# A change to a kernel

A Trainium2 kernel in raw Bass. Each change is traced through the code before it is run; then its result is given, and at the end why.

## The inputs

From the reference program:

~~~python
kernel_name = 'mk_metaformer_d1_conv_nhwc128_2e5e94'
_drawn_inputs = setup_inputs
def setup_inputs(seed: int = 0):
    np.random.seed(seed)
    _w = jnp.asarray
    def _rec_inputs():
        import jax
        import jax.numpy as jnp
        _gk = jax.random.key(seed)
        x = -0.000125 + 0.9999 * jax.random.normal(jax.random.fold_in(_gk, 1), (16, 128, 128, 128), jnp.float32)
        return x
    x = _rec_inputs()
    def _L0_conv_setup():
        import jax, jax.numpy as jnp
        import numpy as np
        DIM = 128
        WS = 4
        NUM_HEADS = 4
        key = jax.random.key(seed)
        k1, k2, k3, k4 = jax.random.split(key, 4)
        x = jax.random.normal(k1, (16, 128, 128, DIM), dtype=jnp.float32)
        w_qkv = jax.random.normal(k2, (DIM, 3 * DIM), dtype=jnp.float32) * (1.0 / np.sqrt(DIM))
        w_proj = jax.random.normal(k3, (DIM, DIM), dtype=jnp.float32) * (1.0 / np.sqrt(DIM))
        b_proj = jax.random.normal(k4, (DIM,), dtype=jnp.float32) * 0.01
        return {'x': x, 'w_qkv': w_qkv, 'w_proj': w_proj, 'b_proj': b_proj}
    _L0_conv_all = _L0_conv_setup()
    _L0_conv_in = {k: v for k, v in _L0_conv_all.items() if k in ('w_qkv', 'w_proj', 'b_proj', )}
    del _L0_conv_all
    def _L0_ffn_setup():
        import jax, jax.numpy as jnp
        import numpy as np
        B, S, D, E, H, O, K = (512, 2048, 128, 64, 512, 128, 8)
        key = jax.random.key(seed)
        k0, k1, k2, k3 = jax.random.split(key, 4)
        x = jax.random.normal(k0, (B, S, D), dtype=jnp.float32)
        gate_w = jax.random.normal(k1, (E, D), dtype=jnp.float32) * (1.0 / np.sqrt(D))
        gate_b = jnp.zeros((E,), dtype=jnp.float32)
        weight1 = jax.random.uniform(k2, (E, D + 1, H), dtype=jnp.float32, minval=-1.0, maxval=1.0) * (1.0 / np.sqrt(D + 1))
        weight2 = jax.random.uniform(k3, (E, H + 1, O), dtype=jnp.float32, minval=-1.0, maxval=1.0) * (1.0 / np.sqrt(H + 1))
        return {'x': x, 'gate_w': gate_w, 'gate_b': gate_b, 'weight1': weight1, 'weight2': weight2}
    _L0_ffn_all = _L0_ffn_setup()
    _L0_ffn_in = {k: v for k, v in _L0_ffn_all.items() if k in ('gate_w', 'gate_b', 'weight1', 'weight2', )}
    del _L0_ffn_all
    return {
        "x": x,
        "L0_conv_w_qkv": _L0_conv_in["w_qkv"],
        "L0_conv_w_proj": _L0_conv_in["w_proj"],
        "L0_conv_b_proj": _L0_conv_in["b_proj"],
        "L0_ffn_gate_w": _L0_ffn_in["gate_w"],
        "L0_ffn_gate_b": _L0_ffn_in["gate_b"],
        "L0_ffn_weight1": _L0_ffn_in["weight1"],
        "L0_ffn_weight2": _L0_ffn_in["weight2"],
    }
def setup_inputs(seed=0):
    import zlib
    import numpy as np
    out = dict(_drawn_inputs(seed))
    spreads = {'L0_ffn_gate_b': (0.0, 0.1)}
    factors = {'L0_conv_b_proj': 5.889,
     'L0_ffn_gate_w': 8.0,
     'L0_ffn_weight1': 8.0,
     'L0_ffn_weight2': 8.0}
    for name, (base, spread) in spreads.items():
        noise = np.random.default_rng([zlib.crc32(name.encode()), seed]).standard_normal(out[name].shape)
        drawn = base * np.exp(spread * noise) if base else spread * noise
        out[name] = jnp.asarray(drawn.astype(out[name].dtype))
    for name, factor in factors.items():
        out[name] = (out[name] * factor).astype(out[name].dtype)
    return out
~~~

## The kernel

This version passes the check below. Parts that the changes do not touch are left out, as marked.

~~~python
from contextlib import ExitStack
import concourse.bass as bass
from concourse import mybir
F32 = mybir.dt.float32
BF16 = mybir.dt.bfloat16
U32 = mybir.dt.uint32
ALU = mybir.AluOpType
ACT = mybir.ActivationFunctionType
X = mybir.AxisListType.X
P = 128
MASKED = -1e30
XT, QKV, SC, SM, PT, PV, ADD, LN2, GATE = 1, 2, 3, 4, 5, 6, 7, 8, 9
def metaformer_layer(nc, x, w_qkv, w_proj, b_proj, gate_w, gate_b, weight1, weight2, out):
    B, HH, WW, C = x.shape
    E, _, HID = weight1.shape
    HEADS = 4
    HD = C // HEADS
    J = 4
    BT = P * J
    S = HH * WW
    NBLK = B * S // BT
    CH = 8
    NCH = NBLK // CH
    QCH = NCH // B
    G = BT // 32
    K8 = 8
    KEPT = 2 * K8 + 1
    PAIRS = B // 2
    NE = E // 8
    RING = 16
    SCALE = float(HD) ** -0.5
    assert C == P and E == 64 and HID == 4 * P and BT == 4 * WW and NBLK == CH * NCH
    x_blk = x.rearrange("b h w c -> (b h w) c").rearrange("(n p j) c -> n p (j c)", p=P, j=J)
    out_rows = out.rearrange("b h w c -> (b h w) c")
    out_blk = out_rows.rearrange("(n p j) c -> n p (j c)", p=P, j=J)
    expert_dram = nc.dram_tensor("expert_rows", (B, E, C), F32, kind="Internal").ap()
    ctx = ExitStack()
    with ctx:
        def sb(name, shape, dt=F32):
            return ctx.enter_context(nc.sbuf_tensor(name, shape, dt))
        def sem(name):
            return ctx.enter_context(nc.semaphore(name))
        arena_a = sb("arena_a", [P, 8192])
        arena_b = sb("arena_b", [P, 8192])
        arena_c = sb("arena_c", [P, 4096])
        arena_d = sb("arena_d", [P, 2176])
        xin = [arena_d[:, 512 * i:512 * i + 512] for i in range(4)]
        xt = [arena_a[:, 512 * i:512 * i + 512] for i in range(8)]
        kbd = [arena_a[:, 4096 + 2048 * i:6144 + 2048 * i] for i in range(2)]
# ... lines 50 to 57 left out
        gathered = arena_a[:, :].rearrange("p (n c) -> p n c", c=C)
        wsel = arena_b[:, :].rearrange("p (b n) -> p b n", b=PAIRS)
        onehot = arena_c[:, :].rearrange("p (n m) -> p n m", m=64)
        oT = [sb(f"oT{i}", [P, 512]) for i in range(2)]
        tn = [sb(f"tn{i}", [P, 512]) for i in range(2)]
        tnT = [sb(f"tnT{i}", [P, 512]) for i in range(2)]
        logits = sb("logits", [P, CH * 256])
        early = sb("early", [P, 1024])
        w_sb = sb("w_sb", [P, 3 * C])
# ... lines 67 to 90 left out
        i8 = sb("i8", [P, 8], U32)
        negm = sb("negm", [P, 1])
        kept_of_chunk = sb("kept_of_chunk", [P, NCH * KEPT])
        b1_in = sb("b1_in", [E, HID])
        b1T = sb("b1T", [P, J, E])
# ... lines 96 to 98 left out
        bank = [ctx.enter_context(nc.psum_tensor(f"bank{i}", [P, 512], F32)) for i in range(8)]
# ... lines 100 to 148 left out
        v8_ready = sem("v8_ready")
        i8_ready = sem("i8_ready")
        negm_ready = sem("negm_ready")
        early_copied = sem("early_copied")
        chunk_kept = sem("chunk_kept")
        chunk_summed = sem("chunk_summed")
        w1_loaded = [sem(f"w1_loaded{i}") for i in range(RING)]
        w2_loaded = [sem(f"w2_loaded{i}") for i in range(RING)]
        biases_loaded = sem("biases_loaded")
        def slots(eng, step):
            for n in range(2 * CH):
                step(n, n % CH, lambda k, n=n: 0 <= n - k < NBLK, None)
            with eng.Fori(0, NCH - 2) as c:
                for u in range(CH):
                    step(CH * c + (2 * CH + u), u, lambda k: True, c)
            for n in range(NBLK, NBLK + CH + 6):
                step(n, n % CH, lambda k, n=n: 0 <= n - k < NBLK, n // CH - 2)
        def wait_uses(eng, s, n, u, k, ring, per, more=0):
            b = n - k
            if isinstance(b, int):
                if b // ring + 1 + more > 0:
                    eng.wait_ge(s[b % ring], per * (b // ring + 1 + more))
            else:
                off = 2 * CH + u - k
                c8 = n - (2 * CH + u)
                eng.wait_ge(s[off % ring], c8 * (per // ring) + per * (off // ring + 1 + more))
        def after(eng, s, value):
            if not isinstance(value, int) or value > 0:
                eng.wait_ge(s, value)
        def grouped(ap):
            return ap.rearrange("p (a g w) -> p a g w", a=16, w=2)
        def windows(ap):
            return ap.rearrange("p (g a w) -> p a g w", a=16, w=2)
        main = nc.Block()
        with main as block:
            @block.sync
            def _(sp):
                sp.dma_start(w_sb[:, :], w_qkv).then_inc(consts_loaded, 16)
                sp.dma_start(wp_sb[:, :], w_proj).then_inc(consts_loaded, 16)
                sp.dma_start(bp_sb[:, :], b_proj.rearrange("(a c) -> a c", a=1).to_broadcast([P, C]))\
                  .then_inc(consts_loaded, 16)
                sp.dma_start(gw_in[:, :], gate_w).then_inc(consts_loaded, 16)
                for h in range(2):
                    sp.dma_start(gb2[64 * h:64 * h + 64, :], gate_b.rearrange("(e a) -> e a", a=1))\
                      .then_inc(consts_loaded, 16)
                for b in range(2):
                    sp.dma_start(xin[b], x_blk[b]).then_inc(x_loaded[b], 16)
                sp.dma_start(b1_in[:, :], weight1[:, C, :]).then_inc(biases_loaded, 16)
                for h in range(2):
                    sp.dma_start(b2_sb[64 * h:64 * h + 64, :], weight2[:, HID, :]).then_inc(biases_loaded, 16)
                sp.wait_ge(zeroed, 5)
                def step(n, u, has, chunk):
                    if has(-2):
                        if has(2):
                            sp.wait_ge(xb_ready, n - 2 + 1)
                        sp.dma_start(xin[(u + 2) % 4], x_blk[bass.ds(n + 2, 1)].rearrange("a p c -> (a p) c"))\
                          .then_inc(x_loaded[(u + 2) % 4], 16)
                    if has(LN2):
                        after(sp, t_ready, n - LN2 + 1)
                        sp.dma_start(out_blk[bass.ds(n - LN2, 1)].rearrange("a p c -> (a p) c"),
                                     xt[(u - LN2) % 8]).then_inc(stored[(u - LN2) % 8], 16)
                    if has(QKV):
                        i = (u - QKV) % 2
                        if has(QKV + 2):
                            sp.wait_ge(scored, n - QKV - 2 + 1)
                        after(sp, kT_ready, n - QKV + 1)
                        for h in range(HEADS):
                            sp.dma_start(kbd[i][32 * h:32 * h + 32, 512 * h:512 * h + 512],
                                         kT[i][32 * h:32 * h + 32, :]).then_inc(kbd_moved[i], 16)
                    if has(PT):
                        i = (u - PT) % 2
                        after(sp, pT_ready, n - PT + 1)
                        for g in range(4):
                            sp.dma_start(pbd[i][32 * g:32 * g + 32, 512 * g:512 * g + 512],
                                         pT[i][32 * g:32 * g + 32, :]).then_inc(pbd_moved[i], 16)
                for n in range(2 * CH):
                    step(n, n % CH, lambda k, n=n: 0 <= n - k < NBLK, None)
                with sp.Fori(0, NCH - 3) as c:
                    for u in range(CH):
                        step(CH * c + (2 * CH + u), u, lambda k: True, None)
                for n in range(NBLK - CH, NBLK + CH):
                    step(n, n % CH, lambda k, n=n: 0 <= n - k < NBLK, None)
                    e = n - (NBLK - CH)
                    sp.dma_start(w1r[:, e, :], weight1[e, 0:C, :]).then_inc(w1_loaded[e], 16)
                    sp.dma_start(w2r[:, e, :], weight2[e, 0:HID, :].rearrange("(p a) o -> p (a o)", a=J))\
                      .then_inc(w2_loaded[e], 16)
                for i in range(8):
                    sp.wait_ge(stored[i], 16 * (NBLK // 8))
            @block.gpsimd
            def _(pool):
                pool.memset(ident[:, :], 0.0).then_inc(ident_zero, 1)
                pool.memset(arena_a[:, 4096:8192], 0.0).then_inc(zeroed, 1)
                pool.memset(arena_b[:, 0:4096], 0.0).then_inc(zeroed, 1)
                pool.memset(eps8[:, 0:4], 1e-6).then_inc(consts_set, 1)
                pool.memset(eps8[:, 4:8], 1e-5).then_inc(consts_set, 1)
                pool.memset(minus_half[:, :], -0.5).then_inc(consts_set, 1)
                pool.wait_ge(ident_zero, 1)
                pool.affine_select(out=ident[:, :], in_=ident[:, :], compare_op=ALU.not_equal, fill=1.0,
                                   base=0, pattern=[[-1, P]], channel_multiplier=1).then_inc(consts_set, 1)
                pool.wait_ge(consts_set, 4)
                pool.wait_ge(consts_loaded, 96)
                def step(n, u, has, chunk):
                    ln1, ln2 = has(0), has(LN2)
                    lo, hi = (0 if ln1 else 4), (8 if ln2 else 4)
                    i = u % 2
                    if has(XT):
                        b = xt[(u - XT) % 8].rearrange("p (j c) -> p j c", j=J)
                        if has(XT + 8):
                            wait_uses(pool, stored, n, u, XT + 8, 8, 16)
                            pool.wait_ge(tn_ready, n - XT - 8 + 1)
                        pool.wait_ge(xn_ready, n - XT + 1)
                        pool.tensor_tensor(b, xin[(u - XT) % 4].rearrange("p (j c) -> p j c", j=J), bp_sb[:, :].unsqueeze(1).to_broadcast([P, J, C]), ALU.add)\
                            .then_inc(xb_ready, 1)
                    if ln1 or ln2:
                        pool.wait_ge(var_ready, n + 1)
                        if has(2):
                            pool.wait_ge(xn_ready, n - 2 + 1)
                        if has(LN2 + 2):
                            pool.wait_ge(tn_ready, n - LN2 - 2 + 1)
                        pool.tensor_tensor(rstd[i][:, lo:hi], vareps[i][:, lo:hi], minus_half[:, lo:hi], ALU.pow)\
                            .then_inc(rstd_ready, 1)
                    if has(SM):
                        k = (u - SM) % 2
                        b = pr[k].rearrange("p (a m) -> p a m", m=32)
                        if ln2:
                            pool.wait_ge(nmr_ready, n + 1)
                            if has(LN2 + 2):
                                pool.wait_ge(t_turned, n - LN2 - 2 + 1)
                        pool.wait_ge(rc_ready, n - SM + 1)
                        pool.tensor_tensor(b, b, rc[k][:, :].unsqueeze(2).to_broadcast([P, G, 32]), ALU.mult)\
                            .then_inc(p_normed, 1)
                    if ln2:
                        t = xt[(u - LN2) % 8]
                        k = (u - LN2) % 2
                        if not has(SM):
                            pool.wait_ge(nmr_ready, n + 1)
                            pool.wait_ge(t_turned, n - LN2 - 2 + 1)
                        for j in range(J):
                            ins = pool.tensor_scalar(tn[k][:, C * j:C * j + C], t[:, C * j:C * j + C],
                                                     rstd[i][:, 4 + j:5 + j], nmr[i][:, 4 + j:5 + j],
                                                     ALU.mult, ALU.add)
                        ins.then_inc(tn_ready, 1)
                slots(pool, step)
            @block.tensor
            def _(pe):
# ... lines 294 to 302 left out
                pe.wait_ge(zeroed, 5)
                def step(n, u, has, chunk):
                    if has(QKV):
                        i = (u - QKV) % 2
# ... lines 307 to 378 left out
            def _(act):
                act.wait_ge(consts_set, 4)
                nc.scalar.activation(early[:, 0:1], ident[:, 0:1], ACT.Exp).then_inc(exp_primed, 1)
                act.wait_ge(exp_primed, 1)
                act.sem_inc(chunk_summed, 1)
                act.wait_ge(gw_turned, 1)
                nc.scalar.activation(gwT[:, :], ps_t[:, 0:E], ACT.Copy).then_inc(gwT_ready, 1)
                act.wait_ge(gw_turned, 2)
                nc.scalar.activation(b1T[:, :, :], ps_x[:, 0:J * E].rearrange("p (a e) -> p a e", a=J), ACT.Copy)\
                    .then_inc(gwT_ready, 1)
                act.wait_ge(gwT_ready, 2)
                def step(n, u, has, chunk):
                    if has(GATE + 1):
                        k = (u - GATE - 1) % CH
                        if k == 0 and chunk is not None:
                            act.wait_ge(early_copied, chunk + 1)
                        if k == 4 and chunk is not None:
                            act.wait_ge(chunk_summed, chunk + 2)
                        act.wait_ge(gate_done, n - GATE - 1 + 1)
                        place = early if k < 4 else logits
                        nc.scalar.activation(place[:, 256 * k:256 * k + 256], ps_t[:, 0:256], ACT.Identity,
                                             bias=gb2[:, 0:1]).then_inc(l_ready, 1)
                    if has(QKV):
                        i = (u - QKV) % 2
                        act.wait_ge(k_done, n - QKV + 1)
                        if has(QKV + 2):
                            wait_uses(act, kbd_moved, n, u, QKV + 2, 2, 64)
                        nc.scalar.activation(kT[i], ps_k[:, :], ACT.Copy).then_inc(kT_ready, 1)
                    if has(XT):
                        act.wait_ge(x_turned, n - XT + 1)
                        if has(XT + 2):
                            act.wait_ge(v_done, n - XT - 2 + 1)
                        nc.scalar.activation(windows(xnT[(u - XT) % 2]), grouped(ps_x[:, :]), ACT.Copy)\
                            .then_inc(xnT_ready, 1)
                    if has(SM):
                        act.wait_ge(shifted, n - SM + 1)
                        b = pr[(u - SM) % 2]
                        nc.scalar.activation(b, b, ACT.Exp, scale=SCALE).then_inc(exp_done, 1)
                    if has(QKV):
                        i = (u - QKV) % 2
# ... lines 419 to 438 left out
                            act.wait_ge(pv_done, n - QKV - 4 + 1)
                        nc.scalar.activation(v[(u - QKV) % 4], ps_v[:, :], ACT.Copy).then_inc(v_ready, 1)
                    if has(0):
                        i = u % 2
                        act.wait_ge(nmr_ready, n + 1)
                        if has(2):
                            act.wait_ge(x_turned, n - 2 + 1)
                        for j in range(J):
                            ins = nc.scalar.activation(xn[i][:, C * j:C * j + C], xin[u % 4][:, C * j:C * j + C],
                                                       ACT.Identity, bias=nmr[i][:, j:j + 1],
                                                       scale=rstd[i][:, j:j + 1])
                        ins.then_inc(xn_ready, 1)
                    if u == 7 and has(GATE + 6):
                        act.wait_ge(l_ready, n - GATE - 3 + 1)
                        if chunk is not None:
                            act.wait_ge(chunk_summed, chunk + 2)
                        nc.scalar.activation(logits[:, 0:1024], early[:, :], ACT.Copy).then_inc(early_copied, 1)
                    if u == 5 and chunk is not None:
                        act.wait_ge(negm_ready, chunk + 1)
                        act.wait_ge(chunk_kept, chunk + 2)
                        act.wait_ge(chunk_summed, chunk + 1)
                        nc.scalar.activation(logits[:, :], logits[:, :], ACT.Exp, bias=negm[:, 0:1],
                                             accum_out=kept_of_chunk[:, bass.ds(KEPT * chunk + 2 * K8, 1)]).then_inc(chunk_summed, 1)
                slots(act, step)
            @block.vector
            def _(dve):
                dve.memset(mask_q[:, :].bitcast(U32), 0).then_inc(mask_zero, 1)
                dve.memset(mask_k[:, :].bitcast(U32), 0).then_inc(mask_zero, 1)
                dve.wait_ge(mask_zero, 2)
                for row in range(2):
                    dve.memset(mask_q[32 * row:32 * row + 1, row::2], 1.0).then_inc(zeroed, 1)
                dve.memset(mask_k[0:1, 1::2], MASKED)
                dve.memset(mask_k[32:33, 0::2], MASKED).then_inc(zeroed, 1)
                dve.memset(base[0:64, :], 0.0)
                dve.memset(base[64:128, :], 1.0).then_inc(base_ready, 1)
                dve.wait_ge(base_ready, 1)
                dve.sem_inc(chunk_kept, 1)
                dve.wait_ge(consts_set, 4)
                def step(n, u, has, chunk):
# ... lines 478 to 491 left out
                    if ln1 or ln2:
# ... lines 493 to 504 left out
                        after(dve, nmr_ready, n - 1)
                        dve.tensor_tensor(mean2[i][:, lo:hi], r[:, lo:hi, 1], r[:, lo:hi, 4], ALU.add)
                        dve.tensor_tensor(mdiff[:, lo:hi], r[:, lo:hi, 1], r[:, lo:hi, 4], ALU.subtract)\
                           .then_inc(mdiff_ready, 1)
                        dve.tensor_tensor(csum[:, lo:hi], r[:, lo:hi, 2], r[:, lo:hi, 5], ALU.add)\
                           .then_inc(csum_ready, 1)
                        dve.wait_ge(mdiff_ready, n + 1)
                        dve.scalar_tensor_tensor(out=mdiff2[:, lo:hi], in0=mdiff[:, lo:hi], scalar=C / 4.0,
                                                 in1=mdiff[:, lo:hi], op0=ALU.mult, op1=ALU.mult)\
                           .then_inc(mdiff2_ready, 1)
                        dve.wait_ge(csum_ready, n + 1)
                        dve.wait_ge(mdiff2_ready, n + 1)
                        dve.tensor_tensor(cvar[:, lo:hi], mdiff2[:, lo:hi], csum[:, lo:hi], ALU.add)\
                           .then_inc(cvar_ready, 1)
                        dve.wait_ge(cvar_ready, n + 1)
                        after(dve, rstd_ready, n - 1)
                        dve.scalar_tensor_tensor(out=vareps[i][:, lo:hi], in0=cvar[:, lo:hi], scalar=1.0 / C,
                                                 in1=eps8[:, lo:hi], op0=ALU.mult, op1=ALU.add)\
                           .then_inc(var_ready, 1)
                    if has(ADD):
                        dve.wait_ge(xb_ready, n - ADD + 1)
                        dve.wait_ge(y_done, n - ADD + 1)
                        b = xt[(u - ADD) % 8]
                        dve.tensor_tensor(b, ps_y[:, :], b, ALU.add).then_inc(t_ready, 1)
                    if has(PT):
                        k = (u - PT) % 2
# ... lines 531 to 535 left out
                    if has(SM):
                        k = (u - SM) % 2
                        dve.wait_ge(exp_done, n - SM + 1)
                        dve.tensor_reduce(sm[k][:, :], pr[k].rearrange("p (a m) -> p a m", m=32), X, ALU.add)\
                           .then_inc(sm_ready, 1)
                        dve.wait_ge(sm_ready, n - SM + 1)
                        if has(SM + 2):
                            dve.wait_ge(p_normed, n - SM - 2 + 1)
                        dve.reciprocal(rc[k][:, :], sm[k][:, :]).then_inc(rc_ready, 1)
                    if u == 1 and chunk is not None:
                        dve.wait_ge(l_ready, CH * chunk + CH)
                        dve.wait_ge(early_copied, chunk + 1)
                        dve.wait_ge(chunk_kept, chunk + 1)
                    if ln1 or ln2:
                        dve.wait_ge(rstd_ready, n + 1)
                        if has(2):
                            dve.wait_ge(xn_ready, n - 2 + 1)
                        if has(LN2 + 2):
                            dve.wait_ge(tn_ready, n - LN2 - 2 + 1)
                        dve.scalar_tensor_tensor(out=nmr[i][:, lo:hi], in0=mean2[i][:, lo:hi], scalar=-0.5,
                                                 in1=rstd[i][:, lo:hi], op0=ALU.mult, op1=ALU.mult)\
                           .then_inc(nmr_ready, 1)
                    if u == 1 and chunk is not None:
                        dve.max(v8[:, :], logits[:, :]).then_inc(v8_ready, 1)
                    if u == 4 and chunk is not None:
                        dve.wait_ge(v8_ready, chunk + 1)
                        dve.wait_ge(chunk_summed, chunk + 1)
                        dve.tensor_scalar(negm[:, :], v8[:, 0:1], -1.0, None, ALU.mult).then_inc(negm_ready, 1)
                        dve.max_index(i8[:, :], v8[:, :], logits[:, :]).then_inc(i8_ready, 1)
                        dve.tensor_copy(kept_of_chunk[:, bass.ds(KEPT * chunk, K8)], v8[:, :])
                        dve.wait_ge(i8_ready, chunk + 1)
                        dve.wait_ge(base_ready, chunk + 1)
                        dve.tensor_scalar(kept_of_chunk[:, bass.ds(KEPT * chunk + K8, K8)], i8[:, :], 2.0,
                                          base[:, 0:1], ALU.mult, ALU.add).then_inc(chunk_kept, 1)
                    if u == 5 and chunk is not None:
                        dve.wait_ge(chunk_kept, chunk + 2)
                        dve.tensor_scalar(base[:, :], base[:, :], float(CH * BT), None, ALU.add)\
                           .then_inc(base_ready, 1)
                slots(dve, step)
        cand = arena_d[:, 0:PAIRS * 2 * 4 * KEPT].rearrange("p (b f m) -> p b f m", b=PAIRS, f=2)
        iota64 = sb("iota64", [P, 64])
        earlier = arena_d[:, 1088:1088 + K8 * P]
        top_m = sb("top_m", [P, PAIRS])
        rel_m = sb("rel_m", [P, PAIRS, 8])
        den = sb("den", [P, PAIRS])
        rden = sb("rden", [P, PAIRS])
        top_v = sb("top_v", [P, PAIRS, K8])
        top_i = sb("top_i", [P, PAIRS, K8], U32)
        top_f = sb("top_f", [P, 64])
        top_p = sb("top_p", [P, 64])
        tokf = sb("tokf", [P, 64])
        toku = sb("toku", [P, 64], U32)
        twice = sb("twice", [P, 64])
        put_f = sb("put_f", [P, 64])
        put_u = sb("put_u", [P, 64], U32)
        g_raw = sb("g_raw", [P, 64, 6])
        g_mv = sb("g_mv", [P, 64, 2])
        g_var = sb("g_var", [P, 64])
        g_rstd = sb("g_rstd", [P, 64])
        g_coef = sb("g_coef", [P, 64])
        g_mean = sb("g_mean", [P, 64])
        g_off = sb("g_off", [P, PAIRS])
        TOKENS_AT = {2: (3,), 4: (4,), 6: (5,), 7: (6,)}
        STATS = (0, 1, 2), (3, 4, 5), (6,), (7,)
# ... lines 600 to 602 left out
        h_rows = tnT
        tok_rows = logits[:, 0:1024], logits[:, 1024:2048]
        hits = early
        outs = [arena_c[:, 3072 + 512 * i:3584 + 512 * i].rearrange("p (a o) -> p a o", a=J) for i in range(2)]
# ... lines 607 to 615 left out
        toku_ready = sem("toku_ready")
        gathers_in = [sem(f"gathers_in{b}") for b in range(PAIRS)]
        h_copied = sem("h_copied")
        h_turned = sem("h_turned")
# ... lines 620 to 628 left out
        o_done = sem("o_done")
        o_copied = sem("o_copied")
        o_stored = [sem(f"o_stored{i}") for i in range(2)]
        eo_loaded = sem("eo_loaded")
        eo_ready = sem("eo_ready")
        tokr_done = sem("tokr_done")
        tokr_copied = sem("tokr_copied")
        tokr_used = sem("tokr_used")
        wsel_ready = sem("wsel_ready")
        put_ready = sem("put_ready")
        rows_done = sem("rows_done")
        rows_added = sem("rows_added")
        rows_put = sem("rows_put")
        ps_h, ps_e, ps_r, ps_w = bank[0:2], bank[2:4], bank[4:6], bank[6:8]
        kept8 = cand.rearrange("p b f (q m) -> p b (f q) m", m=KEPT)
        cand_v, cand_t, cand_s = kept8[:, :, :, 0:K8], kept8[:, :, :, K8:2 * K8], kept8[:, :, :, 2 * K8]
        values = arena_b[:, 0:PAIRS * 64].rearrange("p (b m) -> p b m", b=PAIRS)
        cand_m = kept8[:, :, :, 0]
        with nc.Block() as block:
            @block.sync
            def _(sp):
                for par in range(2):
                    for hf in range(2):
                        sp.dma_start(cand[64 * par:64 * par + 64, :, hf, :],
                                     kept_of_chunk[64 * hf:64 * hf + 64, :]
                                     .rearrange("p (b r m) -> p b r m", r=2, m=4 * KEPT)[:, :, par, :])\
                          .then_inc(cands_moved, 16)
                for g in range(RING // 8, NE):
                    for e in range(8 * g, 8 * g + 8):
                        if e % 4 == 0:
                            sp.wait_ge(h_done, (e - RING) // 4 + 1)
                        sp.dma_start(w1r[:, e % RING, :], weight1[e, 0:C, :]).then_inc(w1_loaded[e % RING], 16)
                    sp.wait_ge(o_done, g - RING // 8 + 1)
                    for e in range(8 * g, 8 * g + 8):
                        sp.dma_start(w2r[:, e % RING, :], weight2[e, 0:HID, :].rearrange("(p a) o -> p (a o)", a=J))\
                          .then_inc(w2_loaded[e % RING], 16)
                for i in range(2):
                    sp.wait_ge(o_stored[i], 128)
                for par in range(2):
                    sp.dma_start(expert_out[64 * par:64 * par + 64, :, :],
                                 expert_dram.rearrange("(b r) e o -> r e b o", r=2)[par])\
                      .then_inc(eo_loaded, 16)
            @block.gpsimd
            def _(pool):
                pool.iota(iota64[:, :], pattern=[[1, 64]], base=0, channel_multiplier=0,
                          allow_small_or_imprecise_dtypes=True).then_inc(tail_consts, 1)
                pool.memset(earlier[:, :], 1.0).then_inc(tail_consts, 1)
                pool.wait_ge(tail_consts, 2)
                last = earlier[:, (K8 - 1) * P:]
                pool.affine_select(out=last, in_=last, compare_op=ALU.is_gt, fill=0.0, base=0,
                                   pattern=[[-1, P]], channel_multiplier=1).then_inc(tail_consts, 1)
                def gather(b):
                    pool.wait_ge(toku_ready, b + 1)
                    for n in range(K8 * b, K8 * b + K8):
                        pool.indirect_dma_start(gathered[:, n, :], None, out_rows,
                                                bass.IndirectOffsetOnAxis(ap=toku[:, n:n + 1], axis=0))\
                            .then_inc(gathers_in[b], 16)
                def rstd_of(i):
                    n = slice(K8 * STATS[i][0], K8 * STATS[i][-1] + K8)
                    pool.wait_ge(g_var_ready, i + 1)
                    pool.tensor_tensor(g_rstd[:, n], g_var[:, n], minus_half[:, n], ALU.pow)\
                        .then_inc(g_rstd_ready, 1)
                for b in range(PAIRS):
                    gather(b)
                    if b == 4:
                        rstd_of(0)
                    if b == 6:
                        rstd_of(1)
                rstd_of(2)
                rstd_of(3)
                for g in range(NE):
                    pool.wait_ge(h_placed, 2 * g + 2)
                    hv = hid[g % 2][:, :].rearrange("p (e a b) -> p e a b", e=8, a=J)
                    pool.tensor_tensor(hv, hv, b1T[:, :, 8 * g:8 * g + 8].rearrange("p a e -> p e a").unsqueeze(3)
                                       .to_broadcast([P, 8, J, B]), ALU.add).then_inc(h_biased, 1)
                for b in range(PAIRS):
                    for q in range(2):
                        pool.wait_ge(rows_added, 2 * b + q + 1)
                        if q == 0:
                            pool.wait_ge(put_ready, b + 1)
                        for k in range(4):
                            n = K8 * b + 4 * q + k
                            pool.indirect_dma_start(out_rows, bass.IndirectOffsetOnAxis(ap=put_u[:, n:n + 1], axis=0),
                                                    gathered[:, n, :], None, bounds_check=B * S - 1,
                                                    oob_is_err=False).then_inc(rows_put, 16)
                pool.wait_ge(rows_put, 64 * 16)
            @block.vector
            def _(dve):
                count = [0]
                def keep(ins):
                    count[0] += 1
                    ins.then_inc(d_step, 1)
                def kept():
                    dve.wait_ge(d_step, count[0])
                dve.wait_ge(tail_consts, 3)
                dve.wait_ge(cands_moved, 4 * 16)
                keep(dve.tensor_copy(values.rearrange("p b (c k) -> p b c k", k=K8), cand_v))
                keep(dve.tensor_reduce(top_m[:, :], cand_m, X, ALU.max))
                kept()
                dve.tensor_tensor(rel_m[:, :, :], cand_m, top_m[:, :].unsqueeze(2).to_broadcast([P, PAIRS, 8]),
                                  ALU.subtract).then_inc(m_shift, 1)
                for b in range(PAIRS):
                    ins = dve.max(top_v[:, b, :], values[:, b, :])
                keep(ins)
                kept()
                for b in range(PAIRS):
                    ins = dve.max_index(top_i[:, b, :], top_v[:, b, :], values[:, b, :])
                keep(ins)
                kept()
                keep(dve.tensor_copy(top_f[:, :], top_i[:, :, :].rearrange("p b k -> p (b k)")))
                kept()
                for b in range(PAIRS):
                    o = onehot[:, K8 * b:K8 * b + K8, :]
                    n = slice(K8 * b, K8 * b + K8)
                    keep(dve.tensor_tensor(o, iota64[:, :].unsqueeze(1).to_broadcast([P, K8, 64]),
                                           top_f[:, n].unsqueeze(2).to_broadcast([P, K8, 64]), ALU.is_equal))
                    kept()
                    oc = o.rearrange("p k (c m) -> p k c m", m=K8)
                    keep(dve.tensor_tensor(oc, oc, cand_t[:, b, :, :].unsqueeze(1).to_broadcast([P, K8, 8, K8]),
                                           ALU.mult))
                    kept()
                    keep(dve.tensor_reduce(tokf[:, n], o, X, ALU.add))
                    kept()
                    dve.tensor_copy(toku[:, n], tokf[:, n]).then_inc(toku_ready, 1)
                tv = top_v[:, :, :]
                dve.tensor_tensor(top_p[:, :].rearrange("p (b k) -> p b k", k=K8), tv,
                                  top_m[:, :].unsqueeze(2).to_broadcast([P, PAIRS, K8]), ALU.subtract)\
                   .then_inc(v_shift, 1)
                dve.wait_ge(m_exp, 1)
                keep(dve.tensor_tensor(rel_m[:, :, :], rel_m[:, :, :], cand_s, ALU.mult))
                kept()
                keep(dve.tensor_reduce(den[:, :], rel_m[:, :, :], X, ALU.add))
                kept()
                keep(dve.reciprocal(rden[:, :], den[:, :]))
                kept()
                dve.wait_ge(v_exp, 1)
                tp = top_p[:, :].rearrange("p (b k) -> p b k", k=K8)
                keep(dve.tensor_tensor(tp, tp, rden[:, :].unsqueeze(2).to_broadcast([P, PAIRS, K8]), ALU.mult))
                kept()
                def stats(i):
                    n0, n1 = K8 * STATS[i][0], K8 * STATS[i][-1] + K8
                    for b in STATS[i]:
                        dve.wait_ge(gathers_in[b], K8 * 16)
                    for n in range(n0, n1):
                        ins = dve.bn_stats(g_raw[:, n, :], gathered[:, n, :])
                    keep(ins)
                    kept()
                    for n in range(n0, n1):
                        ins = dve.bn_aggr(g_mv[:, n, :], g_raw[:, n, :])
                    keep(ins)
                    kept()
                    dve.tensor_scalar(g_var[:, n0:n1], g_mv[:, n0:n1, 1], 1e-5, None, ALU.add)\
                       .then_inc(g_var_ready, 1)
                def pool_rows(i):
                    n0, n1 = K8 * STATS[i][0], K8 * STATS[i][-1] + K8
                    b0, b1 = STATS[i][0], STATS[i][-1] + 1
                    dve.wait_ge(g_rstd_ready, i + 1)
                    keep(dve.tensor_tensor(g_coef[:, n0:n1], g_rstd[:, n0:n1], top_p[:, n0:n1], ALU.mult))
                    kept()
                    keep(dve.scalar_tensor_tensor(out=g_mean[:, n0:n1], in0=g_mv[:, n0:n1, 0], scalar=-1.0,
                                                  in1=g_coef[:, n0:n1], op0=ALU.mult, op1=ALU.mult))
                    kept()
                    keep(dve.tensor_reduce(g_off[:, b0:b1], g_mean[:, n0:n1].rearrange("p (b k) -> p b k", k=K8),
                                           X, ALU.add))
                    kept()
                    for k in range(K8):
                        for b in STATS[i]:
                            n = K8 * b + k
                            dst = pooled[b // 4][:, C * (b % 4):C * (b % 4) + C]
                            if k == 0:
                                ins = dve.tensor_scalar(dst, gathered[:, n, :], g_coef[:, n:n + 1],
                                                        g_off[:, b:b + 1], ALU.mult, ALU.add)
                            else:
                                ins = dve.scalar_tensor_tensor(out=dst, in0=gathered[:, n, :],
                                                               scalar=g_coef[:, n:n + 1], in1=dst,
                                                               op0=ALU.mult, op1=ALU.add)
                        if k < K8 - 1:
                            keep(ins)
                            kept()
                    ins.then_inc(pooled_ready, 1)
                def select(b, ranks=range(K8)):
                    rows = tok_rows[b % 2]
                    dve.wait_ge(tokr_copied, b + 1)
                    for k in ranks:
                        n = K8 * b + k
                        dst = wsel[:, b, :] if k == 0 else hits[:, :]
                        keep(dve.tensor_scalar(dst, rows, tokf[:, n:n + 1], top_p[:, n:n + 1],
                                               ALU.is_equal, ALU.mult))
                        if k:
                            kept()
                            keep(dve.tensor_tensor(wsel[:, b, :], wsel[:, b, :], hits[:, :], ALU.add))
                            kept()
                def find_first(b):
                    rows = tok_rows[b % 2]
                    for k in range(K8):
                        n = K8 * b + k
                        m = P * (k + 1)
                        ins = dve.scalar_tensor_tensor(out=hits[:, 0:m], in0=rows[:, 0:m], scalar=tokf[:, n:n + 1],
                                                       in1=earlier[:, P * K8 - m:], op0=ALU.is_equal, op1=ALU.mult,
                                                       accum_out=twice[:, n:n + 1])
                        keep(ins)
                        kept()
                    n = slice(K8 * b, K8 * b + K8)
                    put = dve.scalar_tensor_tensor(out=put_f[:, n], in0=twice[:, n], scalar=float(2 * B * S),
                                                   in1=tokf[:, n], op0=ALU.mult, op1=ALU.add)
                    put.then_inc(tokr_used, 1)
                    dve.wait_ge(tokr_used, b + 1)
                    dve.tensor_copy(put_u[:, n], put_f[:, n]).then_inc(put_ready, 1)
                def add_rows(b):
                    for q in range(2):
                        n = K8 * b + 4 * q
                        dve.wait_ge(rows_done, 2 * b + q + 1)
                        rows = gathered[:, n:n + 4, :].rearrange("p n c -> p (n c)")
                        dve.tensor_tensor(rows, ps_r[q][:, :], rows, ALU.add).then_inc(rows_added, 1)
                select(0)
                stats(0)
                find_first(0)
                pool_rows(0)
                stats(1)
                select(1, range(0, 4))
                pool_rows(1)
                stats(2)
                stats(3)
                pool_rows(2)
                pool_rows(3)
                select(1, range(4, K8))
                find_first(1)
                for b in range(2, 5):
                    select(b)
                    find_first(b)
                select(5)
                dve.wait_ge(eo_loaded, 32)
                dve.tensor_tensor(expert_out[:, :, :], expert_out[:, :, :],
                                  b2_sb[:, :].unsqueeze(1).to_broadcast([P, PAIRS, C]), ALU.add)\
                   .then_inc(eo_ready, 1)
                add_rows(0)
                add_rows(1)
                find_first(5)
                add_rows(2)
                select(6)
                add_rows(3)
                find_first(6)
                add_rows(4)
                select(7)
                add_rows(5)
                find_first(7)
                add_rows(6)
                add_rows(7)
            @block.scalar
            def _(act):
                act.wait_ge(m_shift, 1)
                nc.scalar.activation(rel_m[:, :, :], rel_m[:, :, :], ACT.Exp).then_inc(m_exp, 1)
                act.wait_ge(v_shift, 1)
                nc.scalar.activation(top_p[:, :], top_p[:, :], ACT.Exp).then_inc(v_exp, 1)
                def rows_of_tokens(b):
                    if b >= 2:
                        act.wait_ge(tokr_used, b - 1)
                    for q in range(2):
                        act.wait_ge(tokr_done, 2 * b + q + 1)
                        ins = nc.scalar.activation(tok_rows[b % 2][:, 512 * q:512 * q + 512], ps_w[q][:, :], ACT.Copy)
                    ins.then_inc(tokr_copied, 1)
                for b in range(3):
                    rows_of_tokens(b)
                for q in range(2):
                    act.wait_ge(pooled_turned, q + 1)
                    nc.scalar.activation(
                        pooledT[:, 0:B * E].rearrange("p (e m) -> p e m", m=B)[:, :, 8 * q:8 * q + 8],
                        ps_e[q][:, :].rearrange("p (m e) -> p e m", e=E), ACT.Copy).then_inc(pooledT_ready, 1)
                nc.scalar.activation(pooledT[:, B * E:], ident[:, 0:B], ACT.Copy).then_inc(pooledT_ready, 1)
                for g in range(NE):
                    for h in range(2):
                        act.wait_ge(h_done, 2 * g + h + 1)
                        if g:
                            act.wait_ge(h_turned, 2 * (g - 1) + h + 1)
                        nc.scalar.activation(h_rows[h][:, :], ps_h[h][:, :], ACT.Copy).then_inc(h_copied, 1)
                    for h in range(2):
                        act.wait_ge(h_turned, 2 * g + h + 1)
                        if g >= 2:
                            act.wait_ge(o_done, g - 1)
                        nc.scalar.activation(
                            hid[g % 2][:, 256 * h:256 * h + 256].rearrange("p (q a b) -> p q a b", q=4, a=J),
                            ps_r[h][:, :].rearrange("p (a q d b) -> p q a d b", a=J, q=4, d=2)[:, :, :, 0, :],
                            ACT.Copy).then_inc(h_placed, 1)
                    for b in TOKENS_AT.get(g, ()):
                        rows_of_tokens(b)
                    act.wait_ge(h_biased, g + 1)
                    nc.scalar.activation(hid[g % 2][:, :], hid[g % 2][:, :], ACT.Gelu).then_inc(h_ready, 1)
                    if g % 2:
                        big = g // 2
                        act.wait_ge(o_done, g + 1)
                        if big >= 2:
                            act.wait_ge(o_stored[big % 2], 64)
                        for q in range(4):
                            nc.scalar.activation(outs[big % 2][32 * q:32 * q + B, :, :].rearrange("p a o -> p (a o)"),
                                                 ps_e[big % 2][32 * q:32 * q + B, :], ACT.Copy).then_inc(o_copied, 1)
                        act.wait_ge(o_copied, 4 * (big + 1))
                        for q in range(4):
                            act.dma_start(expert_dram[:, 16 * big + q:16 * big + 16:4, :],
                                          outs[big % 2][32 * q:32 * q + B, :, :]).then_inc(o_stored[big % 2], 16)
                rows_of_tokens(PAIRS - 1)
            @block.tensor
            def _(pe):
                pe.wait_ge(toku_ready, PAIRS)
                def rows_of_tokens(b):
                    for q in range(2):
                        if b:
                            pe.wait_ge(tokr_copied, b)
                        for k in range(4):
                            n = K8 * b + 4 * q + k
                            ins = pe.matmul(ps_w[q][:, P * k:P * k + P], tokf[:, n:n + 1].to_broadcast([P, P]),
                                            ident[:, :], start=True, stop=True)
                        ins.then_inc(tokr_done, 1)
                def hidden(g):
                    for h in range(2):
                        if g:
                            pe.wait_ge(h_copied, 2 * (g - 1) + h + 1)
                        for q in range(4):
                            e = 8 * g + 4 * h + q
                            pe.wait_ge(w1_loaded[e % RING], 16 * (e // RING + 1))
                            ins = pe.matmul(ps_h[h][32 * q:32 * q + 32, :],
                                            pooledT[:, B * e:B * e + 32], w1r[:, e % RING, :], start=True, stop=True)
                        ins.then_inc(h_done, 1)
                def turn_hidden(g):
                    for h in range(2):
                        pe.wait_ge(h_copied, 2 * g + h + 1)
                        if g:
                            pe.wait_ge(h_placed, 2 * (g - 1) + h + 1)
                        for a in range(J):
                            ins = pe.transpose(ps_r[h][:, P * a:P * a + P], h_rows[h][:, a::J], ident[:, :])
                        ins.then_inc(h_turned, 1)
                def expert_rows(g):
                    pe.wait_ge(h_ready, g + 1)
                    big = g // 2
                    if g % 2 == 0 and big >= 2:
                        pe.wait_ge(o_copied, 4 * (big - 1))
                    for m in range(8):
# ... lines 965 to 1002 left out
_INS = ["x", "L0_conv_w_qkv", "L0_conv_w_proj", "L0_conv_b_proj", "L0_ffn_gate_w", "L0_ffn_gate_b",
        "L0_ffn_weight1", "L0_ffn_weight2"]
def kernel(**inputs):
# ... lines 1006 to 1010 left out
    for name in _INS:
        a = _np.ascontiguousarray(inputs[name])
        arrays[f"in_{name}"] = a
        args.append(nc.dram_tensor(f"in_{name}", a.shape, mybir.dt.from_np(a.dtype), kind="ExternalInput").ap())
    args.append(nc.dram_tensor("out_0", inputs["x"].shape, F32, kind="ExternalOutput").ap())
# ... lines 1016 to 1019 left out
~~~

## The check

Each version is built for the chip and then run in the instruction-level simulator with its race detector on. The run must end, and the outputs must be finite and agree with the reference within bounds. A version can fail by a data race, a semaphore race, a deadlock, NaN or inf, wrong values, a read of memory that it has not written, or a refusal by the build. The simulator fills memory that was never written with NaN and refuses most reads of bytes that still belong to an earlier tile.

## Change 1, to the kernel above

~~~diff
--- before.py
+++ after.py
@@ -24,7 +24,7 @@
     QCH = NCH // B
     G = BT // 32
     K8 = 8
-    KEPT = 2 * K8 + 1
+    KEPT = 2 * K8 + 2
     PAIRS = B // 2
     NE = E // 8
     RING = 16
@@ -393,7 +393,7 @@
                         if k == 0 and chunk is not None:
                             act.wait_ge(early_copied, chunk + 1)
                         if k == 4 and chunk is not None:
-                            act.wait_ge(chunk_summed, chunk + 2)
+                            act.wait_ge(chunk_summed, 2 * chunk + 2)
                         act.wait_ge(gate_done, n - GATE - 1 + 1)
                         place = early if k < 4 else logits
                         nc.scalar.activation(place[:, 256 * k:256 * k + 256], ps_t[:, 0:256], ACT.Identity,
@@ -451,14 +451,17 @@
                     if u == 7 and has(GATE + 6):
                         act.wait_ge(l_ready, n - GATE - 3 + 1)
                         if chunk is not None:
-                            act.wait_ge(chunk_summed, chunk + 2)
+                            act.wait_ge(chunk_summed, 2 * chunk + 3)
                         nc.scalar.activation(logits[:, 0:1024], early[:, :], ACT.Copy).then_inc(early_copied, 1)
-                    if u == 5 and chunk is not None:
-                        act.wait_ge(negm_ready, chunk + 1)
-                        act.wait_ge(chunk_kept, chunk + 2)
-                        act.wait_ge(chunk_summed, chunk + 1)
-                        nc.scalar.activation(logits[:, :], logits[:, :], ACT.Exp, bias=negm[:, 0:1],
-                                             accum_out=kept_of_chunk[:, bass.ds(KEPT * chunk + 2 * K8, 1)]).then_inc(chunk_summed, 1)
+                    for half in range(2):
+                        if u == 6 - half and chunk is not None:
+                            act.wait_ge(negm_ready, chunk + 1)
+                            act.wait_ge(chunk_kept, chunk + 2)
+                            act.wait_ge(chunk_summed, 2 * chunk + 2 - half)
+                            part = logits[:, 1024 * half:1024 * half + 1024]
+                            nc.scalar.activation(part, part, ACT.Exp, bias=negm[:, 0:1],
+                                                 accum_out=kept_of_chunk[:, bass.ds(KEPT * chunk + 2 * K8 + half, 1)])\
+                                .then_inc(chunk_summed, 1)
                 slots(act, step)
             @block.vector
             def _(dve):
@@ -559,7 +562,7 @@
                         dve.max(v8[:, :], logits[:, :]).then_inc(v8_ready, 1)
                     if u == 4 and chunk is not None:
                         dve.wait_ge(v8_ready, chunk + 1)
-                        dve.wait_ge(chunk_summed, chunk + 1)
+                        dve.wait_ge(chunk_summed, 2 * chunk + 1)
                         dve.tensor_scalar(negm[:, :], v8[:, 0:1], -1.0, None, ALU.mult).then_inc(negm_ready, 1)
                         dve.max_index(i8[:, :], v8[:, :], logits[:, :]).then_inc(i8_ready, 1)
                         dve.tensor_copy(kept_of_chunk[:, bass.ds(KEPT * chunk, K8)], v8[:, :])
@@ -574,9 +577,10 @@
                 slots(dve, step)
         cand = arena_d[:, 0:PAIRS * 2 * 4 * KEPT].rearrange("p (b f m) -> p b f m", b=PAIRS, f=2)
         iota64 = sb("iota64", [P, 64])
-        earlier = arena_d[:, 1088:1088 + K8 * P]
+        earlier = arena_d[:, 1152:1152 + K8 * P]
         top_m = sb("top_m", [P, PAIRS])
         rel_m = sb("rel_m", [P, PAIRS, 8])
+        chunk_sum = sb("chunk_sum", [P, PAIRS, 8])
         den = sb("den", [P, PAIRS])
         rden = sb("rden", [P, PAIRS])
         top_v = sb("top_v", [P, PAIRS, K8])
@@ -641,7 +645,8 @@
         rows_put = sem("rows_put")
         ps_h, ps_e, ps_r, ps_w = bank[0:2], bank[2:4], bank[4:6], bank[6:8]
         kept8 = cand.rearrange("p b f (q m) -> p b (f q) m", m=KEPT)
-        cand_v, cand_t, cand_s = kept8[:, :, :, 0:K8], kept8[:, :, :, K8:2 * K8], kept8[:, :, :, 2 * K8]
+        cand_v, cand_t = kept8[:, :, :, 0:K8], kept8[:, :, :, K8:2 * K8]
+        cand_s = [kept8[:, :, :, 2 * K8 + half] for half in range(2)]
         values = arena_b[:, 0:PAIRS * 64].rearrange("p (b m) -> p b m", b=PAIRS)
         cand_m = kept8[:, :, :, 0]
         with nc.Block() as block:
@@ -722,6 +727,7 @@
                     dve.wait_ge(d_step, count[0])
                 dve.wait_ge(tail_consts, 3)
                 dve.wait_ge(cands_moved, 4 * 16)
+                keep(dve.tensor_tensor(chunk_sum[:, :, :], cand_s[0], cand_s[1], ALU.add))
                 keep(dve.tensor_copy(values.rearrange("p b (c k) -> p b c k", k=K8), cand_v))
                 keep(dve.tensor_reduce(top_m[:, :], cand_m, X, ALU.max))
                 kept()
@@ -755,7 +761,7 @@
                                   top_m[:, :].unsqueeze(2).to_broadcast([P, PAIRS, K8]), ALU.subtract)\
                    .then_inc(v_shift, 1)
                 dve.wait_ge(m_exp, 1)
-                keep(dve.tensor_tensor(rel_m[:, :, :], rel_m[:, :, :], cand_s, ALU.mult))
+                keep(dve.tensor_tensor(rel_m[:, :, :], rel_m[:, :, :], chunk_sum[:, :, :], ALU.mult))
                 kept()
                 keep(dve.tensor_reduce(den[:, :], rel_m[:, :, :], X, ALU.add))
                 kept()
@@ -865,14 +871,16 @@
                 add_rows(1)
                 find_first(5)
                 add_rows(2)
-                select(6)
+                select(6, range(0, 4))
                 add_rows(3)
+                select(6, range(4, K8))
+                add_rows(4)
                 find_first(6)
-                add_rows(4)
-                select(7)
                 add_rows(5)
+                select(7, range(0, 4))
+                add_rows(6)
+                select(7, range(4, K8))
                 find_first(7)
-                add_rows(6)
                 add_rows(7)
             @block.scalar
             def _(act):
~~~

### Trace

1. Hunks in order.
- `KEPT` 17 to 18: alters `kept_of_chunk` [P, NCH*KEPT], `cand`, `kept8` and every `KEPT * chunk` offset.
- ACT gate write with k == 4: waits `chunk_summed >= 2*chunk+2`.
- ACT copy of `early` at u == 7: waits `2*chunk+3`. The Exp of `logits` becomes two halves, half 1 at u == 5 and half 0 at u == 6, each with its own accumulator column and increment.
- DVE at u == 4: waits `2*chunk+1`.
- `earlier` moves to 1152 of `arena_d`; `chunk_sum` [P, 8, 8] is new.
- `cand_s` becomes a list of two views; DVE adds them into `chunk_sum`, and the `rel_m` product reads `chunk_sum`.
- The DVE tail reorders `select`, `add_rows` and `find_first` for batches 3 to 7.

2. Sizes. B = 16, S = 16384, BT = 512, so NBLK = 512, NCH = 64, QCH = 4. `kept_of_chunk` has 64*18 = 1152 columns. `cand` has 8*2*4*18 = 1152 columns, so 0:1152 of `arena_d`. `earlier` is 1152:2176, and `arena_d` is 2176 wide: an exact fit with no overlap. The DMA source splits as b = 8, r = 2, m = 72, product 1152, matching `cand[.., :, hf, :]` of [64, 8, 72]. Any other alias in columns 2112:2176 would sit in omitted lines; none is printed. SBUF growth is 256 bytes for `kept_of_chunk` and 256 for `chunk_sum`; the total cannot be formed from the printed lines.

3. `chunk_summed` on the first trip, chunk 0, n = 16 to 23. `act.sem_inc(chunk_summed, 1)` gives 1.
- DVE at u = 4 waits 1: met.
- ACT at u = 5 runs half = 1 (6 - 1 = 5), waits 2*0+2-1 = 1: met, raising the count to 2.
- At u = 6 the gate write has k = (6-10)%8 = 4 and waits 2, so `logits[:, 1024:1280]` is overwritten only after half 1 has completed.
- Later in u = 6, half 0 waits 2 and raises the count to 3.
- At u = 7 the `early` copy into `logits[:, 0:1024]` waits 3, after half 0.

The order half 1 first, then half 0, is the one the overwrites need.

4. Could a different increment meet a wait? Half 0 waits `2*chunk+2` before it runs, so the two increments are ordered. A middle chunk 30: DVE waits 61, half 1 waits 61, gate waits 62, half 0 waits 62, copy waits 63. Chunk 31 at DVE u = 4 waits 63, which covers both readers of `negm` from chunk 30. `max_index` reads all of `logits` before Exp: both halves wait `chunk_kept >= chunk+2`, incremented by an instruction that waits for `i8_ready`. The DVE `max` of the next chunk waits for `early_copied` and `l_ready`, and the copy that feeds the former follows half 0. This closes for the body of the loop.

5. Last trips. `slots` ends with `for n in range(NBLK, NBLK + CH + 6)`, that is n = 512 to 525, with `chunk = n // CH - 2`.
- n = 512 to 519: chunk 62, u = 0 to 7, a full set. Half 1 at n = 517 waits 125, half 0 at n = 518 waits 126, the copy at n = 519 (`has(15)`: 504, true) waits 127, met.
- n = 520 to 525: chunk 63, u = 0 to 5 only.

Question: does chunk 63 reach u == 6? The value u = 6 would need n = 526, and the range stops at 525. `if u == 6 - half and chunk is not None` is met at n = 525 for half = 1 only. Half 0 of chunk 63 is never emitted on ACT.

6. What is left unwritten. For chunk 63 the half-1 accumulator is column 18*63+16+1 = 1151. Half 0 would write column 1150. The printed DVE writes for chunk 63 are `bass.ds(KEPT * chunk, K8)`, 1134 to 1141, and `KEPT * chunk + K8`, 1142 to 1149. So no printed line writes column 1150 of `kept_of_chunk` on any partition, and no printed memset covers that tensor. The earlier version did its whole Exp at u == 5, which the range of CH + 6 steps just reaches.

7. Does a hang come first? No wait asks for the missing increment: the final count is 1 + 2*63 + 1 = 128, and the largest printed waits are 127 (DVE u = 4 of chunk 63, half 1 of chunk 63, copy of chunk 62). The main block therefore ends normally.

8. First reader of column 1150. In the second block sync issues `sp.dma_start(cand[64 * par:..., hf, :], kept_of_chunk[64 * hf:..., :]...)`. Chunk 63 is b = 7, r = 1, position 3 of 4, so the par = 1 transfers carry the unwritten column into `cand` partitions 64 to 127. DVE then reads it in `tensor_tensor(chunk_sum, cand_s[0], cand_s[1], ALU.add)`. If the value were carried on as NaN, `rel_m`, `den[:, 7]`, `rden` and the `top_p` weights of batch 7 on those partitions would be NaN too, and reach `out` through `pooled` and the scaled `wsel` rows.

9. Remaining places. `chunk_sum` is written under `keep`, and `kept()` runs before its later read in the `rel_m` product, so it is ordered; operands are fp32 SBUF at the same start partition 0. `cand_s` waits for all 64 of `cands_moved`, the full DMA count the Trainium skill's DMA page requires. `select(6, range(4, K8))` adds into `wsel[:, 6, :]` after `kept()` from the first half, and `add_rows` writes `gathered`, not `hits`. `find_first(6)` follows both parts of `select(6)`, and `select(7)` follows `find_first(6)`, so `hits` is reused in order. ACT's last `rows_of_tokens(7)` waits `tokr_used >= 6`, given by `find_first(5)`, which is still earlier. The PE side that signals `rows_done` is partly omitted, so the moved `add_rows(4)` to `add_rows(6)` cannot be tested fully; printed lines show no cycle.

10. Forecast. The missing half 0 of chunk 63 is certain on every schedule and met at the start of the tail, before the reordered batches. The failure should be a read of `kept_of_chunk` column 1150, which nothing writes; since unwritten memory is NaN, a report as NaN is the nearest alternative. No deadlock or race is expected ahead of it.

Verdict before the run: it reads memory that it has not written, or goes out of bounds (chance of passing: 3 in 100).

### Result

The version read memory that it had not written, or went out of bounds.

~~~text
RuntimeError: Attempt to read data for sbuf tensor kept_of_chunk (id: 53) accessed memory that's partially uninitialized
~~~

## Trying a fix

Steps 5, 6 and 8 hold: `kept_of_chunk` in the message is read with column 1150 unwritten, because `slots` stops at n = 525 while half 0 of chunk 63 needs u == 6, n = 526. Extending the shared range by one supplies that step and keeps the split.

~~~diff
--- before.py
+++ after.py
@@ -162,5 +162,5 @@
                 for u in range(CH):
                     step(CH * c + (2 * CH + u), u, lambda k: True, c)
-            for n in range(NBLK, NBLK + CH + 6):
+            for n in range(NBLK, NBLK + CH + 7):
                 step(n, n % CH, lambda k, n=n: 0 <= n - k < NBLK, n // CH - 2)
         def wait_uses(eng, s, n, u, k, ring, per, more=0):
~~~

At n = 526, chunk is 63 and ACT emits half 0, whose wait for 128 is met by half 1; column 1150 is then written and the count ends at 129. Printed Pool and DVE steps add nothing there, since `has` is false for their offsets. The PE step is partly left out but likely adds nothing. The larger risk is the reordered tail: the PE lines behind `rows_done` are left out, and a different order there could deadlock. Chance of passing: 83 in 100.

The patched version passed the check.

The run confirms that emitting u = 6 for chunk 63 ends the refused read. The patch cures the fault, as half 0 now runs, and gives up no part of the change; the printed lines show no other place to mend. The forecast puts the empty DVE step down to `has`, but its chunk work is guarded by `u == 1`, `u == 4` and `u == 5`. Its words on PE guess at left-out lines. The patched version was not run on a chip.

## Why change 1 failed

The deciding rule comes from the code: every piece of a chunk's work must be emitted for every chunk, the drain's last one included. That a version can fail by a read of bytes never written comes from the check. Before the change the single Exp stood at `u == 5`, the last slot that the drain reached.

A chip would be harmed too (not run): the code never computes half of chunk 63's exponential sum, so `den` takes stale bytes in its place.

The trace in hindsight. Step 5 decided it, by running the final range to its last trip, and step 6 tied it to one column; both hold. Step 6 rested partly on left-out lines for the absence of another writer. The message names only the tensor, but the patched version, which adds that slot alone, passed, and that bears the step out. The pass also shows no fault in the simulator from the exact fit of `earlier` (step 2) or from the reordered `add_rows` against the left-out PE lines (step 9); it settles neither for a chip.

To carry over. When a piece of per-chunk work in a software-pipelined loop moves to a later slot, recount the drain loop's last trip to see whether the final chunk still reaches that slot, and whether every accumulator column then has a writer.
